# A change to a kernel

A Trainium2 kernel in raw Bass. Each change is traced through the code before it is run; then its result is given, and at the end why.

## The inputs

From the reference program:

~~~python
kernel_name = 'mk_decoder_preln_d1_seqx_r8_b1c0e4'
~~~

The reference program's inputs, by name, type and shape:

~~~text
x: float32 [16, 128, 256]
ctx_2048: float32 [16, 128, 256]
L0_attn_W_qkv: float32 [256, 768]
L0_attn_b_qkv: float32 [768]
L0_attn_W_out: float32 [256, 256]
L0_attn_b_out: float32 [256]
L0_xattn_Wh: float32 [2, 128, 128]
L0_xattn_wg_w: float32 [256, 256]
L0_xattn_wo_w: float32 [256, 256]
L0_xattn_gn_gamma: float32 [256]
L0_xattn_gn_beta: float32 [256]
L0_ffn_W_up: float32 [256, 256]
L0_ffn_W_down: float32 [256, 256]
L0_ffn_W_gate: float32 [8, 256]
L0_ffn_W_expert: float32 [256, 256]
~~~

## The kernel

This version passes the check below. Parts that the changes do not touch are left out, as marked.

~~~python
from contextlib import ExitStack
import concourse.bass as bass
from concourse import mybir
ALU = mybir.AluOpType
ACT = mybir.ActivationFunctionType
F32 = mybir.dt.float32
F32R = mybir.dt.float32r
BF16 = mybir.dt.bfloat16
AX_X = mybir.AxisListType.X
P = 128
LN_EPS = 1e-5
GN_EPS = 1e-3
WINDOW = 64
HEADS = 16
DH = 16
ATT_SCALE = float(DH) ** -0.5
def kernel_body(nc, x, ctx_in, first_in, w_qkv, const_in, weights_in, mask_in, out):
    B, S, D = x.shape
    KT = D // P
    TPC = 2
    NC = B // TPC
    TOK = TPC * P
    NW = S // WINDOW
    PAIRS = HEADS // 2
    ROWS = 2 * DH
    VW = DH + 1
    NU = P // ROWS
    W2 = KT * D
    E = weights_in.shape[1] // KT - 6 * D
    W_EX = KT * (D + E)
    STEPS = NC - 2
    IN_PASS = 2
    PART = (3 * W2 + W_EX) // STEPS
    assert S == P and D == 2 * P and NW == 2 and PART * STEPS == 3 * W2 + W_EX
    with ExitStack() as ctx:
        def sb(name, shape, dt=F32):
            return ctx.enter_context(nc.sbuf_tensor(name, shape, dt))
        def pb(name):
            return ctx.enter_context(nc.psum_tensor(name, [P, 512], F32))
        def sem(name):
            return ctx.enter_context(nc.semaphore(name))
        def pair(name, shape):
            return sb(name + "_hi", shape, F32R), sb(name + "_lo", shape, F32R)
# ... lines 44 to 84 left out
        def norm_set(m):
            return tuple(sb(f"{n}{m}", [P, TPC, w] if w else [P, TPC]) for n, w in
                         (("bn", 6), ("mv", 2), ("ve", 0), ("rs", 0), ("neg_mean", 0), ("shift", 0)))
# ... lines 88 to 97 left out
        def third_of(buffer, n, r):
            return buffer[:, :, :].rearrange("p a b -> p (a b)")[:, n * 2 * D:(n + 1) * 2 * D].rearrange(
                "p (a b) -> p a b", a=r)
        def sixth_of(n, r):
            return w_raw[:, n * 2 * D:(n + 1) * 2 * D].rearrange("p (a b) -> p a b", a=r)
# ... lines 103 to 112 left out
        def v_pair(c):
            if c < 3:
                return v_split[c][0][:, :, :], v_split[c][1][:, :, :]
            if c < 6:
                hi, lo = ((0, 1), (2, 3), (4, 5))[c - 3]
                return third_of(wqkv[hi // 3], hi % 3, KT), third_of(wqkv[lo // 3], lo % 3, KT)
            return wout if c == 6 else (x2nT_0[0][:, :, :], x2nT_0[1][:, :, :])
        def x1nT_of(c):
            if c == NC - 1:
                parts = x1nT_last
            elif c == NC - 2:
                parts = hT
            else:
                parts = x1nT_sets[max(0, c - IN_PASS)]
            return parts[0][:, :, :], parts[1][:, :, :]
# ... lines 128 to 139 left out
        def part_of(packed, first, width):
            return tuple(p.rearrange("p a b -> p (a b)")[:, first:first + KT * width]
                         .rearrange("p (k n) -> p k n", k=KT) for p in (packed[0][:, :, :], packed[1][:, :, :]))
# ... lines 143 to 160 left out
        x1nT_ps, w_ps, qp_ps, vx_ps, sc_ps = map(sem, "x1nT_ps w_ps qp_ps vx_ps sc_ps".split())
        s_ps, pT_ps, pv_ps = map(sem, "s_ps pT_ps pv_ps".split())
        k_sb, q_sb, vt_sb, x1_sb, w_sb, qp_sb, va_sb = map(
            sem, "k_sb q_sb vt_sb x1_sb w_sb qp_sb va_sb".split())
        kp_ps, kp_sb, xf_sb = map(sem, "kp_ps kp_sb xf_sb".split())
        hT_hi, hT_lo, attT_hi, attT_lo, x1nT_hi, x1nT_lo = map(
            sem, "hT_hi hT_lo attT_hi attT_lo x1nT_hi x1nT_lo".split())
        max_sb, sub_sb, exp_sb, pT_sb, rsum_sb, att_sb = map(sem, "max_sb sub_sb exp_sb pT_sb rsum_sb att_sb".split())
        kh_dma, vh_dma = map(sem, "kh_dma vh_dma".split())
# ... lines 170 to 186 left out
        def tiles(ap):
            return ap.rearrange("p (t d) -> p t d", t=TPC)
        def halves(bank, n=512):
            return bank[:, 0:n].rearrange("p (k n) -> p k n", k=KT)
        def gate(engine, c, k, done):
            engine.tensor_tensor(z_full[c % 2][:, k, :], yT[c % 2][:, k, :], wT_all[:, k, c, :],
                                 ALU.mult).then_inc(done, 1)
        def z_lo(engine, c, done):
            engine.tensor_tensor(zT[c % 2][1], z_full[c % 2], zT[c % 2][0].bitcast(F32),
                                 ALU.subtract).then_inc(done, 1)
        VALUE_ORDER = (0, 1, 2, 3, 4, 7, 5, 6)
        SPLIT_ORDER = (0, 1, 2, 4, 7, 5, 3, 6)
        O_BANKS = (o_bank, g_bank[1])
        WAKE = 21
        FILL = 5
# ... lines 202 to 206 left out
            def load_wqkv(m, landed):
                at = slice(m * D, (m + 1) * D)
                sp.dma_start(wqkv_raw[:, :, at], w_dram[:, :, at]).then_inc(landed, 16)
# ... lines 210 to 218 left out
            def spread_keys(c):
                sp.wait_ge(k_sb, c + 1)
                sp.wait_ge(s_ps, c)
                for n in range(P // DH):
                    rows = slice(DH * n, DH * n + DH)
                    sp.dma_start(k_two[rows, :, n % 2, :], kT[rows, :, :]).then_inc(kh_dma, 16)
            def spread_values(c):
                sp.wait_ge(vt_sb, c + 1)
                if c > 0:
                    sp.wait_ge(pv_ps, TPC * c)
                for w in range(NW):
                    for h in range(2):
                        sp.dma_start(v_pairs[WINDOW * h:WINDOW * (h + 1), :, w, h, :, :],
                                     v_tok[WINDOW * w:WINDOW * (w + 1), h, :, :, :]).then_inc(vh_dma, 16)
# ... lines 233 to 260 left out
            def rsqrt(c, mv, ve, rs, ag, pe, ps, eps):
                pool.wait_ge(ag, TPC * (c + 1))
                pool.tensor_tensor(ve[:, :], mv[:, :, 1], eps[:, :], ALU.add).then_inc(pe, 1)
                pool.wait_ge(pe, c + 1)
                pool.tensor_tensor(rs[:, :], ve[:, :], minus_half[:, :], ALU.pow).then_inc(ps, 1)
            def norm1(c):
                rsqrt(c, mv1, ve1, rs1, ag1, pe1, ps1, ln_eps)
                if c < 2:
                    return
                pool.tensor_tensor(neg1[:, :], mv1[:, :, 0], minus_one[:, :], ALU.mult).then_inc(nm1, 1)
                pool.wait_ge(ps1, c + 1)
                pool.wait_ge(nm1, c - 1)
                pool.wait_ge(hT_ps, c)
                for t in range(TPC):
                    pool.tensor_scalar(hn[:, t, :], x_all[:, c, t * D:(t + 1) * D], neg1[:, t:t + 1], rs1[:, t:t + 1],
                                       ALU.add, ALU.mult).then_inc(hn_sb, 1)
            def add_bias(c):
                pool.wait_ge(hn_sb, TPC * (c + 1))
                for t in range(TPC):
                    xt = x_all[:, c, t * D:(t + 1) * D]
                    pool.tensor_tensor(xt, xt, bout_sb, ALU.add).then_inc(xb_sb, 1)
            def split_later(s):
                pool.wait_ge(ld_w, 16)
                raw = w_raw[:, 2 * W2:].rearrange("p (a b) -> p a b", b=PART)[:, s, :]
                pool.tensor_copy(later[0][:, s, :], raw).then_inc(later_hi, 1)
                pool.wait_ge(later_hi, s + 1)
                pool.tensor_tensor(later[1][:, s, :], raw, later[0][:, s, :].bitcast(F32),
                                   ALU.subtract).then_inc(later_lo, 1)
            pool.memset(v_tok[:, :, :, :, DH:VW], 1.0).then_inc(pool_const, 1)
            pool.memset(v_pairs[:, :, :, :, :, :], 0.0).then_inc(pool_const, 1)
            norm1(0)
            norm1(1)
            pool.wait_ge(ld_const, 16)
            for t in range(TPC):
                pool.tensor_copy(bv_two[:, t * D:(t + 1) * D], bv_sb).then_inc(bv_twice, 1)
            pool.wait_ge(ld_wag, 16)
            def split_wag(m):
                raw = w_raw[:, m * W2:(m + 1) * W2].rearrange("p (k n) -> p k n", k=KT)
                pool.tensor_copy(wag[0][:, m], raw).then_inc(wag_hi, 1)
                pool.wait_ge(wag_hi, m + 1)
                pool.tensor_tensor(wag[1][:, m], raw, wag[0][:, m].bitcast(F32), ALU.subtract).then_inc(wag_lo, 1)
            split_wag(0)
            split_wag(1)
            add_bias(0)
            add_bias(1)
            def attention(i):
                if i == 0:
                    norm1(2)
                    add_bias(2)
                else:
                    rsqrt(i - 1, mv2, ve2, rs2, ag2, pe2, ps2, ln_eps)
                if i == 0:
                    pool.wait_ge(gram_sb_done, 1)
                    pool.tensor_copy(gram[0][:, :, :], gram_sb[:, :, :]).then_inc(gram_hi, 1)
                    pool.wait_ge(gram_hi, 1)
                    pool.tensor_tensor(gram[1][:, :, :], gram_sb[:, :, :], gram[0][:, :, :].bitcast(F32),
                                       ALU.subtract).then_inc(gram_lo, 1)
                if i + 3 < NC:
                    norm1(i + 3)
                    add_bias(i + 3)
                if i < STEPS:
                    split_later(i)
            for i in range(NC - 1):
                attention(i)
            def norm2(c):
                rsqrt(c, mv2, ve2, rs2, ag2, pe2, ps2, ln_eps)
            def scale_and_shift(c, tensors, nm, pe, ps, sh, eps):
                _, mv, ve, rs, neg_mean, shift = tensors[c % 2]
                pool.tensor_tensor(ve[:, :], mv[:, :, 1], eps[:, :], ALU.add).then_inc(pe, 1)
                pool.tensor_tensor(neg_mean[:, :], mv[:, :, 0], minus_one[:, :], ALU.mult).then_inc(nm, 1)
                pool.wait_ge(pe, c + 1)
                pool.tensor_tensor(rs[:, :], ve[:, :], minus_half[:, :], ALU.pow).then_inc(ps, 1)
                pool.wait_ge(nm, c + 1)
                pool.wait_ge(ps, c + 1)
                pool.tensor_tensor(shift[:, :], neg_mean[:, :], rs[:, :], ALU.mult).then_inc(sh, 1)
            def norm3(c):
                scale_and_shift(c, norm_o, nm3, pe3, ps3, sh3, gn_eps)
            def norm4(c):
                scale_and_shift(c, norm_x2, nm4, pe4, ps4, sh4, ln_eps)
            def add_moe(c):
                pool.tensor_tensor(x_all[:, c, :], x_all[:, c, :], moe.rearrange("p t d -> p (t d)"),
                                   ALU.add).then_inc(out_sb, 1)
            norm2(6)
            norm2(7)
            pool.wait_ge(ag3, 2)
            norm3(0)
            pool.wait_ge(ag3, 4)
            norm3(1)
            pool.wait_ge(ag3, 6)
            norm3(2)
            pool.wait_ge(ag3, 8)
            norm3(3)
            pool.wait_ge(ag3, 10)
            norm3(4)
            pool.wait_ge(yT_sb, 5)
            gate(pool, 2, 0, z0p_sb)
            pool.wait_ge(ag4, 2)
            norm4(0)
            pool.wait_ge(ag3, 12)
            norm3(5)
            pool.wait_ge(zTd_lo, 2)
            pool.wait_ge(zT_hi, 3)
            z_lo(pool, 2, zTp_lo)
            pool.wait_ge(zT_hi, 4)
            z_lo(pool, 3, zTp_lo)
            pool.wait_ge(ag4, 4)
            norm4(1)
            pool.wait_ge(yT_sb, 9)
            pool.wait_ge(zTp_lo, 1)
            gate(pool, 4, 0, z0p_sb)
            pool.wait_ge(ag4, 6)
            norm4(2)
            pool.wait_ge(ag3, 14)
            norm3(6)
            pool.wait_ge(ag4, 8)
            norm4(3)
            pool.wait_ge(dn_sb, 1)
            pool.wait_ge(moe_sb, 2)
            add_moe(0)
            pool.wait_ge(zT_hi, 5)
            z_lo(pool, 4, zTp_lo)
            pool.wait_ge(moe_sb, 4)
            pool.wait_ge(dn_sb, 2)
            add_moe(1)
            pool.wait_ge(ag3, 16)
            norm3(7)
            pool.wait_ge(zT_hi, 7)
            z_lo(pool, 6, zTp_lo)
            pool.wait_ge(ag4, 10)
            norm4(4)
            pool.wait_ge(dn_sb, 3)
            pool.wait_ge(moe_sb, 6)
            add_moe(2)
            pool.wait_ge(ag4, 12)
            norm4(5)
            pool.wait_ge(moe_sb, 8)
            pool.wait_ge(dn_sb, 4)
            add_moe(3)
            pool.wait_ge(ag4, 14)
            norm4(6)
            pool.wait_ge(moe_sb, 10)
            pool.wait_ge(dn_sb, 5)
            add_moe(4)
            pool.wait_ge(ag4, 16)
            norm4(7)
            pool.wait_ge(dn_sb, 6)
            pool.wait_ge(moe_sb, 12)
            add_moe(5)
        @block.scalar
        def _(act):
            act.dma_start(first_sb[:, :], first_in).then_inc(ld_first, 16)
            act.dma_start(mask_sb[:, :], mask_in).then_inc(ld_mask, 16)
            def copy_out(bank, dst, done):
                act.activation(dst, halves(bank), ACT.Copy).then_inc(done, 1)
            def hT_out(c, bank):
                act.wait_ge(hT_ps, c + 1)
                copy_out(bank, hT[0][:, :, :], hT_hi)
            def k_out(c, bank):
                act.wait_ge(k_ps, c + 1)
                for k in range(KT):
                    last = act.activation(kT[:, k, :], halves(bank)[:, k, :], ACT.Identity,
                                          bias=bqk_sb[:, KT + k:KT + k + 1])
                last.then_inc(k_sb, 1)
            def q_out(c, bank):
                act.wait_ge(q_ps, c + 1)
                for k in range(KT):
                    last = act.activation(qT[:, k, :], halves(bank)[:, k, :], ACT.Identity,
                                          bias=bqk_sb[:, k:k + 1])
                last.then_inc(q_sb, 1)
            def exps(i, j):
                act.wait_ge(sub_sb, NU * i + j + 1)
                p = probs[j]
                act.activation(p[:, :, :, :], p[:, :, :, :], ACT.Exp, scale=ATT_SCALE).then_inc(exp_sb, 1)
            def lay_mask(i, j):
                act.wait_ge(pT_sb, NU * i + j + 1)
                act.activation(u_bank[j][:, :], mask_full[:, :], ACT.Copy).then_inc(mask_laid, 1)
            def probsT_out(i, j):
                act.wait_ge(pT_ps, NU * i + j + 1)
                act.activation(probsT[j][:, :], u_bank[j][:, :], ACT.Copy).then_inc(pT_sb, 1)
            def gate_out(c, bank):
                act.activation(wT_all[:, :, c, :], halves(bank), ACT.Relu).then_inc(w_sb, 1)
            def early_values(c, bank):
                act.wait_ge(vx_ps, c + 1)
                copy_out(bank, v_early[c][:, :, :], va_sb)
            def whole_hi(c, copied):
                act.wait_ge(va_sb, copied)
                whole = v_early[c][:, :, :] if c < len(v_early) else v_all[:, c, :, :]
                act.activation(v_pair(c)[0], whole, ACT.Copy).then_inc(vs_hi, 1)
            def bank_hi(c, bank):
                act.wait_ge(vx_ps, VALUE_ORDER.index(c) + 1)
                act.activation(v_pair(c)[0], halves(bank), ACT.Copy).then_inc(vs_hi, 1)
            def attention(i):
                if 2 <= i < 2 + len(v_early):
                    whole_hi(i - 2, i - 1)
                exps(i, 0)
                k_out(i + 1, g_bank[0])
                exps(i, 1)
                probsT_out(i, 0)
                exps(i, 2)
                q_out(i + 1, g_bank[0])
                probsT_out(i, 1)
                exps(i, 3)
                probsT_out(i, 2)
                probsT_out(i, 3)
                if i + 2 < NC:
                    hT_out(i + 2, u_bank[0])
                if i == 0:
                    act.wait_ge(gram_ps, 1)
                    act.activation(gram_sb[:, :, :], halves(c_bank, KT * P), ACT.Copy).then_inc(gram_sb_done, 1)
                else:
                    act.wait_ge(x1nT_ps, i)
                    copy_out(u_bank[1], x1nT_of(i - 1)[0], x1nT_hi)
                if i < 2:
                    early_values(2 * i, g_bank[0])
                lay_mask(i, 2)
                lay_mask(i, 3)
                if i + 2 < NC:
                    act.wait_ge(hT_lo, i + 3)
                lay_mask(i, 0)
                if i > 0:
                    act.wait_ge(x1nT_lo, i)
                lay_mask(i, 1)
                gated = 0 < i <= IN_PASS
                if gated:
                    act.wait_ge(w_ps, i)
                    gate_out(i - 1, g_bank[0])
                if i > IN_PASS:
                    act.wait_ge(qp_ps, i)
                    copy_out(g_bank[0], qpT[:, :, :], qp_sb)
                if i == 0:
                    early_values(1, g_bank[0])
                act.wait_ge(attT_ps, i + 1)
                copy_out(o_bank, attT[0][:, :, :], attT_hi)
                if gated:
                    act.wait_ge(qp_ps, i)
                    copy_out(g_bank[1], qpT[:, :, :], qp_sb)
            act.wait_ge(zeros_set, 1)
            act.activation(exp_warm[:, :], zeros[:, 0:1], ACT.Exp)
            def wqkv_part(m, landed):
                at = slice(m * D, (m + 1) * D)
                act.wait_ge(landed, 16)
                act.activation(wqkv[0][:, :, at], wqkv_raw[:, :, at], ACT.Copy).then_inc(wqkv_hi, 1)
            wqkv_part(1, ld_wk)
            wqkv_part(0, ld_wq)
            act.wait_ge(mask_ps, 1)
            act.activation(mask_full[:, :], c_bank[:, :], ACT.Copy).then_inc(mask_full_sb, 1)
            act.wait_ge(mask_full_sb, 1)
            hT_out(0, g_bank[0])
            wqkv_part(2, ld_wv)
            act.wait_ge(ld_first, 16)
            k_out(0, g_bank[1])
            act.wait_ge(k_sb, 1)
            act.wait_ge(parity_set, 1)
            act.activation(k_two[:, :, 1, :], kT[:, :, :], ACT.Copy, scale=parity[:, 1:2]).then_inc(first_keys, 1)
            q_out(0, g_bank[0])
            hT_out(1, g_bank[1])
            for i in range(NC - 1):
                attention(i)
            def y_out(c, k, bank):
                act.activation(yT[c % 2][:, k, :], halves(bank)[:, k, :], ACT.Identity, scale=gb_sb[:, k:k + 1],
                               bias=gb_sb[:, KT + k:KT + k + 1]).then_inc(yT_sb, 1)
            def x2n_out(c, t, done):
                rs, shift = norm_x2[c % 2][3], norm_x2[c % 2][5]
                act.activation(x2n[c % 2][:, t, :], x_all[:, c, t * D:(t + 1) * D], ACT.Identity,
                               scale=rs[:, t:t + 1], bias=shift[:, t:t + 1]).then_inc(done, 1)
            def on_out(c, bank):
                rs, shift = norm_o[c % 2][3], norm_o[c % 2][5]
                for t in range(TPC):
                    act.activation(on[c % 2][:, t, :], bank[:, t * D:(t + 1) * D], ACT.Identity,
                                   scale=rs[:, t:t + 1], bias=shift[:, t:t + 1]).then_inc(on_sb, 1)
            def z_hi(c):
                act.activation(zT[c % 2][0], z_full[c % 2], ACT.Copy).then_inc(zT_hi, 1)
            def u_hi(c, bank):
                act.activation(uT[c % 2][0], halves(bank), ACT.Relu).then_inc(uT_hi, 1)
            def exp_out(c):
                act.activation(esec[c % 2][:, :], ldiff[c % 2][:, :], ACT.Exp).then_inc(es_sb, 1)
            def moe_out(c, banks):
                for t, bank in enumerate(banks):
                    act.activation(moe[:, t, :], bank[:, 0:D], ACT.Copy,
                                   scale=rw[c % 2][:, t:t + 1]).then_inc(moe_sb, 1)
            def attT_half(t, bank):
                act.wait_ge(attT_ps, NC + t)
                act.activation(attT[0][:, :, t * P:(t + 1) * P], halves(bank)[:, :, t * P:(t + 1) * P],
                               ACT.Copy).then_inc(attT_hi, 1)
            act.wait_ge(kp_ps, 1)
            copy_out(g_bank[0], kT[:, :, :], kp_sb)
            exps(NC - 1, 0)
            exps(NC - 1, 1)
            probsT_out(NC - 1, 0)
            act.wait_ge(vx_ps, 4)
            copy_out(o_bank, v_all[:, 3, :, :], va_sb)
            exps(NC - 1, 2)
            probsT_out(NC - 1, 1)
            bank_hi(4, g_bank[0])
            exps(NC - 1, 3)
            probsT_out(NC - 1, 2)
            probsT_out(NC - 1, 3)
            bank_hi(7, o_bank)
            attT_half(0, g_bank[0])
            act.wait_ge(x1nT_ps, 7)
            copy_out(u_bank[2], x1nT_of(6)[0], x1nT_hi)
            attT_half(1, u_bank[0])
            bank_hi(5, u_bank[3])
            whole_hi(3, 4)
            act.wait_ge(qp_ps, 7)
            act.wait_ge(sc_ps, 6)
            copy_out(u_bank[1], qpT[:, :, :], qp_sb)
            act.wait_ge(w_ps, 3)
            gate_out(2, g_bank[0])
            act.wait_ge(x1nT_ps, 8)
            copy_out(u_bank[2], x1nT_full, xf_sb)
            act.wait_ge(xf_sb, 1)
            act.activation(x1nT_of(7)[0], x1nT_full, ACT.Copy).then_inc(x1nT_hi, 1)
            act.wait_ge(y_ps, 9)
            bank_hi(6, u_bank[3])
            act.wait_ge(w_ps, 4)
            gate_out(3, u_bank[0])
            act.wait_ge(w_ps, 5)
            gate_out(4, g_bank[0])
            act.wait_ge(sh3, 1)
            on_out(0, o_bank)
            act.wait_ge(w_ps, 6)
            gate_out(5, u_bank[3])
            act.wait_ge(sh3, 2)
            on_out(1, u_bank[1])
            act.wait_ge(yT_ps, 1)
            y_out(0, 0, u_bank[2])
            y_out(0, 1, u_bank[2])
            act.wait_ge(w_ps, 7)
            gate_out(6, u_bank[0])
            act.wait_ge(z1_sb, 1)
            act.wait_ge(o_ps, 4)
            z_hi(0)
            act.wait_ge(sh3, 3)
            on_out(2, c_bank)
            act.wait_ge(yT_ps, 2)
            y_out(1, 0, u_bank[2])
            y_out(1, 1, u_bank[2])
            act.wait_ge(sh3, 4)
            on_out(3, o_bank)
            act.wait_ge(w_ps, 8)
            gate_out(7, u_bank[3])
            act.wait_ge(yT_ps, 3)
            y_out(2, 0, u_bank[2])
            y_out(2, 1, u_bank[2])
            act.wait_ge(sh3, 5)
            on_out(4, g_bank[0])
            act.wait_ge(z1_sb, 2)
            act.wait_ge(o_ps, 5)
            z_hi(1)
            act.wait_ge(z1_sb, 3)
            act.wait_ge(z0p_sb, 1)
            z_hi(2)
            act.wait_ge(yT_ps, 4)
            y_out(3, 0, u_bank[2])
            y_out(3, 1, u_bank[2])
            act.wait_ge(sh4, 1)
            x2n_out(0, 0, x2n0_sb)
            act.wait_ge(z1_sb, 4)
            act.wait_ge(z_ps, 2)
            z_hi(3)
            act.wait_ge(x2nT_ps, 1)
            copy_out(u_bank[3], x2nT[0][0], x2nT_hi)
            act.wait_ge(sh3, 6)
            on_out(5, u_bank[1])
            y_out(4, 0, u_bank[2])
            y_out(4, 1, u_bank[2])
            act.wait_ge(up_ps, 1)
            u_hi(0, u_bank[0])
            act.wait_ge(sh4, 2)
            x2n_out(1, 0, x2n0_sb)
            x2n_out(1, 1, x2na_sb)
            act.wait_ge(yT_ps, 6)
            y_out(5, 0, u_bank[2])
            act.wait_ge(x2nT_ps, 2)
            copy_out(u_bank[3], x2nT[1][0], x2nT_hi)
            act.wait_ge(ld_sb, 1)
            exp_out(0)
            act.wait_ge(sh4, 3)
            x2n_out(2, 0, x2n0_sb)
            act.wait_ge(sh3, 7)
# ... lines 642 to 728 left out
        def _(dve):
            def norm_stats(src, bn, mv, ag):
                for t in range(TPC):
                    dve.bn_stats(bn[:, t, :], src(t))
                dve.drain()
                for t in range(TPC):
                    dve.bn_aggr(mv[:, t, :], bn[:, t, :]).then_inc(ag, 1)
            def normalize(c, src, dst, mv, rs, ps, done):
                dve.wait_ge(ps, c + 1)
                for t in range(TPC):
                    dve.tensor_scalar(dst[:, t, :], src(t), mv[:, t, 0:1], rs[:, t:t + 1],
                                      ALU.subtract, ALU.mult).then_inc(done, 1)
            def x_tile(c):
                return lambda t: x_all[:, c, t * D:(t + 1) * D]
            def lo_of(bank, parts, done):
                dve.tensor_tensor(parts[1][:, :, :], halves(bank), parts[0][:, :, :].bitcast(F32),
                                  ALU.subtract).then_inc(done, 1)
            def hT_split(c, bank):
                dve.wait_ge(hT_hi, c + 1)
                lo_of(bank, hT, hT_lo)
            def soften(i, j):
                bank = u_bank[j][:, :].rearrange("p (g k) -> p g k", k=WINDOW)
                if j == 0:
                    dve.wait_ge(s_ps, i + 1)
                dve.tensor_reduce(rowmax[:, j, :], bank, AX_X, ALU.max).then_inc(max_sb, 1)
                dve.wait_ge(max_sb, NU * i + j + 1)
                dve.tensor_tensor(probs[j][:, :, :, :].rearrange("p u h k -> p (u h) k"), bank,
                                  rowmax[:, j, :].unsqueeze(2).broadcast_to([P, TPC * KT * 2, WINDOW]),
                                  ALU.subtract).then_inc(sub_sb, 1)
# ... lines 758 to 768 left out
            def att_out(i, t, bank):
                o = bank[:, 0:HEADS * VW].rearrange("p (h v) -> p h v", v=VW)
                dve.reciprocal(rsum[:, t, :], o[:, :, DH]).then_inc(rsum_sb, 1)
                dve.wait_ge(rsum_sb, TPC * i + t + 1)
                dve.tensor_tensor(att[:, t, :].rearrange("p (h d) -> p h d", d=DH), o[:, :, 0:DH],
                                  rsum[:, t, :].unsqueeze(2).broadcast_to([P, HEADS, DH]),
                                  ALU.mult).then_inc(att_sb, 1)
            def values_lo(c, whole):
                hi, lo = v_pair(c)
                dve.wait_ge(vs_hi, SPLIT_ORDER.index(c) + 1)
                dve.tensor_tensor(lo, whole, hi.bitcast(F32), ALU.subtract).then_inc(vs_lo, 1)
            def norm1_stats(c):
                if c == 0:
                    dve.wait_ge(ld_x0, 16)
                norm_stats(x_tile(c), bn1, mv1, ag1)
            def norm2(c):
                normalize(c, x_tile(c), x1n, mv2, rs2, ps2, x1n_sb)
            def norm2_stats(c):
                dve.wait_ge(x1_sb, c + 1)
                norm_stats(x_tile(c), bn2, mv2, ag2)
            def add_attention(c, bank):
                dve.wait_ge(y_ps, c + 1)
                dve.wait_ge(xb_sb, TPC * (c + 1))
                dve.tensor_tensor(x_all[:, c, :], bank[:, :], x_all[:, c, :], ALU.add).then_inc(x1_sb, 1)
            def attention(i):
                for j in range(3):
                    soften(i, j)
                if i == 0:
                    dve.wait_ge(ld_x2, 16)
                    norm1_stats(2)
                else:
                    add_attention(i - 1, g_bank[1])
                    norm2_stats(i - 1)
                soften(i, 3)
                if i > 0:
                    norm2(i - 1)
                v_out(i + 1, g_bank[1])
                if 2 <= i < 2 + len(v_early):
                    values_lo(i - 2, v_early[i - 2][:, :, :])
                if i + 2 < NC:
                    hT_split(i + 2, u_bank[0])
                if i > 0:
                    dve.wait_ge(x1nT_hi, i)
                    lo_of(u_bank[1], x1nT_of(i - 1), x1nT_lo)
                for t in range(TPC):
                    dve.wait_ge(pv_ps, TPC * i + t + 1)
                    att_out(i, t, O_BANKS[t])
                if i == 0:
                    dve.wait_ge(ld_x, 16)
                if i + 3 < NC:
                    norm1_stats(i + 3)
                dve.wait_ge(attT_hi, i + 1)
                lo_of(o_bank, attT, attT_lo)
            def norm1(c):
                normalize(c, x_tile(c), hn, mv1, rs1, ps1, hn_sb)
            def wqkv_part(n, m, landed):
                at = slice(m * D, (m + 1) * D)
                dve.wait_ge(landed, 16)
                dve.wait_ge(wqkv_hi, n + 1)
                dve.tensor_tensor(wqkv[1][:, :, at], wqkv_raw[:, :, at], wqkv[0][:, :, at].bitcast(F32),
                                  ALU.subtract).then_inc(wqkv_lo, 1)
# ... lines 830 to 851 left out
            def o_stats(c, bank):
                norm_stats(lambda t: bank[:, t * D:(t + 1) * D], norm_o[c % 2][0], norm_o[c % 2][1], ag3)
            def x2_out(c, bank):
                dve.tensor_tensor(x_all[:, c, :], bank[:, :], x_all[:, c, :], ALU.add).then_inc(x2_sb, 1)
            def x2_stats(c):
                norm_stats(x_tile(c), norm_x2[c % 2][0], norm_x2[c % 2][1], ag4)
            def x2n_out(c, t, done):
                mv, rs = norm_x2[c % 2][1], norm_x2[c % 2][3]
                dve.tensor_scalar(x2n[c % 2][:, t, :], x_all[:, c, t * D:(t + 1) * D], mv[:, t, 0:1], rs[:, t:t + 1],
                                  ALU.subtract, ALU.mult).then_inc(done, 1)
            def u_lo(c, bank):
                dve.scalar_tensor_tensor(out=uT[c % 2][1], in0=halves(bank), scalar=0.0, in1=uT[c % 2][0].bitcast(F32),
                                         op0=ALU.max, op1=ALU.subtract).then_inc(uT_lo, 1)
            def route(c, banks):
                for t, bank in enumerate(banks):
                    dve.max(top[c % 2][:, t, :], bank[:, D:D + E]).then_inc(top_sb, 1)
                dve.wait_ge(top_sb, TPC * (c + 1))
                dve.tensor_tensor(ldiff[c % 2][:, :], top[c % 2][:, :, 1], top[c % 2][:, :, 0],
                                  ALU.subtract).then_inc(ld_sb, 1)
# ... lines 871 to 881 left out
            def add_down(c, bank):
                dve.tensor_tensor(x_all[:, c, :], bank[:, :], x_all[:, c, :], ALU.add).then_inc(dn_sb, 1)
            def add_experts(c, banks):
                for t, bank in enumerate(banks):
                    xt = x_all[:, c, t * D:(t + 1) * D]
                    last = dve.scalar_tensor_tensor(out=xt, in0=bank[:, 0:D], scalar=rw[c % 2][:, t:t + 1], in1=xt,
                                                    op0=ALU.mult, op1=ALU.add)
                last.then_inc(em_sb, 1)
            def add_last_down(t, bank):
                xt = x_all[:, NC - 1, t * D:(t + 1) * D]
                dve.tensor_tensor(xt, bank[:, 0:D], xt, ALU.add).then_inc(last_sb, 1)
            def attT_lo_half(t, bank):
                at = slice(t * P, (t + 1) * P)
                dve.wait_ge(attT_hi, NC + t)
                dve.tensor_tensor(attT[1][:, :, at], halves(bank)[:, :, at], attT[0][:, :, at].bitcast(F32),
                                  ALU.subtract).then_inc(attT_lo, 1)
            def add_half(t, bank):
                xt = x_all[:, NC - 1, t * D:(t + 1) * D]
                dve.wait_ge(y_ps, NC + t)
                dve.wait_ge(xb_sb, TPC * NC)
                dve.tensor_tensor(xt, bank[:, 0:D], xt, ALU.add).then_inc(x1_sb, 1)
            def stats_half(t):
                dve.wait_ge(x1_sb, NC + t)
                dve.bn_stats(bn2[:, t, :], x_all[:, NC - 1, t * D:(t + 1) * D])
# ... lines 906 to 1083 left out
            dve.wait_ge(uT_hi, 6)
            u_lo(5, u_bank[0])
            dve.wait_ge(ex_ps, 6)
            route(5, (u_bank[1], g_bank[0]))
            dve.wait_ge(es_sb, 6)
            weigh(5)
            dve.wait_ge(x2nT_hi, 7)
            lo_of(u_bank[3], x2nT[0], x2nT_lo)
            dve.wait_ge(dn_ps, 6)
            add_down(5, c_bank)
            dve.wait_ge(sh4, 8)
            x2n_out(7, 1, x2nd_sb)
            dve.wait_ge(uT_hi, 7)
            u_lo(6, u_bank[0])
            dve.wait_ge(x2nT_hi, 8)
            lo_of(u_bank[3], x2nT[1], x2nT_lo)
            dve.wait_ge(ex_ps, 7)
            route(6, (u_bank[1], g_bank[0]))
            dve.wait_ge(es_sb, 7)
            weigh(6)
            dve.wait_ge(rw_sb, 7)
            add_experts(6, (u_bank[1], g_bank[0]))
            dve.wait_ge(ex_ps, 8)
            route(7, (g_bank[1], u_bank[2]))
            dve.wait_ge(es_sb, 8)
            weigh(7)
            dve.wait_ge(uT_hi, 8)
            u_lo(7, u_bank[0])
            dve.wait_ge(rw_sb, 8)
            add_experts(7, (g_bank[1], u_bank[2]))
            dve.wait_ge(dn_ps, 7)
            dve.wait_ge(em_sb, 1)
            add_down(6, o_bank)
            dve.wait_ge(em_sb, 2)
            for t, bank in enumerate((c_bank, u_bank[3])):
                dve.wait_ge(dn_ps, NC + t)
                add_last_down(t, bank)
        @block.tensor
        def _(pe):
            def turn(bank, src, done):
                for k in range(KT):
                    for t in range(TPC):
                        last = pe.matmul(bank[:, k * TOK + t * P:k * TOK + t * P + P],
                                         src[:, t, k * P:(k + 1) * P], ident, start=(k == t == 0), stop=True,
                                         is_transpose=True, skip_group_check=True)
                last.then_inc(done, 1)
            def features(bank, w, col, srcT, done, lo=None, of=range(KT)):
                for wn, sn in ((0, 0), (1, 0), (0, 1)):
                    if sn == 1 and lo is not None:
                        pe.wait_ge(*lo)
                    for f in of:
                        for k in range(KT):
                            last = pe.matmul(bank[:, f * TOK:(f + 1) * TOK],
                                             w[wn][:, k, col + f * P:col + (f + 1) * P], srcT[sn][:, k, :],
                                             start=(f == wn == sn == k == 0), stop=(sn == 1 and k == KT - 1),
                                             skip_group_check=True)
                if f == KT - 1:
                    last.then_inc(done, 1)
            def tokens(banks, srcT, w, width, col, done, lo=None, of=range(TPC)):
                for sn, wn in ((0, 0), (0, 1), (1, 0)):
                    if sn == 1 and lo is not None:
                        pe.wait_ge(*lo)
                    for t in of:
                        bank, at = banks[t]
                        for k in range(KT):
                            last = pe.matmul(bank[:, at:at + width], srcT[sn][:, k, t * P:(t + 1) * P],
                                             w[wn][:, k, col:col + width], start=(at == sn == wn == k == 0),
                                             stop=(sn == 1 and k == KT - 1), skip_group_check=True)
                last.then_inc(done, 1)
            def both(bank):
                return (bank, 0), (bank, D)
            def mask_product(bank):
                return pe.matmul(bank[:, :], mask_sel, mask.unsqueeze(1).broadcast_to([P, 512 // WINDOW, WINDOW]),
                                 start=True, stop=False, skip_group_check=True)
            def scores(i):
                if i > 0:
                    pe.wait_ge(mask_laid, NU * i)
                    pe.wait_ge(kh_dma, 16 * (P // DH) * i)
                else:
                    pe.wait_ge(first_keys, 2)
                pe.wait_ge(q_sb, i + 1)
                for t in range(TPC):
                    for k in range(KT):
                        for j in range(NU):
                            rows = slice(ROWS * j, ROWS * (j + 1))
                            for w in range(NW):
                                at = t * P + w * WINDOW
                                last = pe.matmul(
                                    u_bank[j][WINDOW * w:WINDOW * (w + 1), (t * KT + k) * P:(t * KT + k + 1) * P],
                                    qT[rows, k, at:at + WINDOW], k_two[rows, k, :, at:at + WINDOW],
                                    start=False, stop=True, skip_group_check=True)
                last.then_inc(s_ps, 1)
            def turn_probs(i, j):
                pe.wait_ge(exp_sb, NU * i + j + 1)
                for u in range(TPC * KT):
                    last = pe.matmul(u_bank[j][:, u * P:(u + 1) * P],
                                     probs[j][:, u, :, :].rearrange("p h k -> p (h k)"), ident,
                                     start=(u == 0), stop=True, is_transpose=True, skip_group_check=True)
                last.then_inc(pT_ps, 1)
            def values_wait(i):
                pe.wait_ge(pT_sb, NU * (i + 1))
                pe.wait_ge(vh_dma, 16 * 2 * NW * (i + 1))
            def values(i, t, bank):
                for j in range(NU):
                    for k in range(KT):
                        pair = k * NU + j
                        for w in range(NW):
                            at = (t * KT + k) * P + WINDOW * w
                            last = pe.matmul(
                                bank[WINDOW * w:WINDOW * (w + 1), pair * 2 * VW:(pair + 1) * 2 * VW],
                                probsT[j][:, at:at + WINDOW], v_pairs[:, t, w, :, pair, :],
                                start=True, stop=True)
                last.then_inc(pv_ps, 1)
            def attention_turn(bank, i=NC - 1):
                for t in range(TPC):
                    pe.wait_ge(att_sb, TPC * i + t + 1)
                    for k in range(KT):
                        mm = pe.transpose(bank[:, k * TOK + t * P:k * TOK + t * P + P],
                                          att[:, t, k * P:(k + 1) * P], ident)
                mm.then_inc(attT_ps, 1)
            def attention_half(t, bank):
                pe.wait_ge(att_sb, TPC * (NC - 1) + t + 1)
                for k in range(KT):
                    mm = pe.transpose(bank[:, k * TOK + t * P:k * TOK + t * P + P], att[:, t, k * P:(k + 1) * P], ident)
                mm.then_inc(attT_ps, 1)
            def cross_queries(c, bank, lo=None):
                srcT = x1nT_of(c)
                for gn, xn in ((0, 0), (1, 0), (0, 1)):
                    if xn == 1 and lo is not None:
                        pe.wait_ge(*lo)
                    for h in range(KT):
                        last = pe.matmul(bank[:, h * TOK:(h + 1) * TOK], gram[gn][:, h, :], srcT[xn][:, h, :],
                                         start=(gn == xn == h == 0), stop=(xn == 1), skip_group_check=True)
                last.then_inc(qp_ps, 1)
            def cross_keys(bank):
                for h in range(KT):
                    last = pe.matmul(bank[:, h * TOK:(h + 1) * TOK], gram_sb[:, h, :], v_all[:, NC - 1, h, :],
                                     start=True, stop=True)
                last.then_inc(kp_ps, 1)
            def cross_products(c, left, right):
                for t in range(TPC):
                    for h in range(KT):
                        last = pe.matmul(c_bank[:, h * P:(h + 1) * P], left[:, h, t * P:(t + 1) * P],
                                         right[:, h, t * P:(t + 1) * P], start=(c == t == h == 0), stop=True,
                                         skip_group_check=True)
                last.then_inc(sc_ps, 1)
            def cross_scores(c):
                pe.wait_ge(qp_sb, c + 1)
                if c == 0:
                    pe.wait_ge(gram_sb_done, 1)
                if c == 3:
                    pe.wait_ge(ld_ctx, 16)
                cross_products(c, v_all[:, c], qpT)
            def last_cross_scores():
                cross_products(NC - 1, kT, x1nT_full)
            def cross_values(c, bank):
                for h in range(KT):
                    for t in range(TPC):
                        last = pe.matmul(bank[:, h * TOK + t * P:h * TOK + (t + 1) * P],
                                         v_all[:, c, h, t * P:(t + 1) * P], wh_sb[:, h, :], start=True, stop=True)
                last.then_inc(vx_ps, 1)
            def split_lo(c):
                pe.wait_ge(vs_lo, SPLIT_ORDER.index(c) + 1)
            def cross_out(c, bank):
                v = v_pair(c)
                split_lo(c)
                for an, vn in ((0, 0), (0, 1), (1, 0)):
                    if c == 0 and an == 1:
                        pe.wait_ge(aT_lo, 1)
                    for h in range(KT):
                        mm = pe.matmul(bank[:, :].rearrange("p (t h e) -> p t h e", t=TPC, h=KT)[:, :, h, :],
                                       aT[an][:, h, :], v[vn][:, h, :], start=(an == vn == h == 0), stop=(an == 1),
                                       skip_group_check=True)
                mm.then_inc(o_ps, 1)
            def stay_awake(products, bank=c_bank):
                for _ in range(products):
                    pe.matmul(bank[:, 0:KT * P], zeros[:, 0:P], zeros[:, 0:KT * P], start=True, stop=True,
                              skip_group_check=True)
            def attention(i):
                scores(i)
                if i > 1:
                    cross_scores(i - 2)
                pe.wait_ge(hT_hi, i + 2)
                if i == 1:
                    pe.wait_ge(va_sb, 2)
                if 1 < i <= IN_PASS + 1:
                    pe.wait_ge(w_sb, i - 1)
                features(g_bank[0], wqkv, D, hT, k_ps, (hT_lo, i + 2))
                if i == 0:
                    pe.wait_ge(ld_const, 16)
                    pe.wait_ge(mask_full_sb, 1)
                    for h in range(KT):
                        mm = pe.matmul(c_bank[:, h * P:(h + 1) * P], whT_sb[:, h, :], whT_sb[:, h, :],
                                       start=True, stop=True)
                    mm.then_inc(gram_ps, 1)
                if i > 0:
                    pe.wait_ge(wag_lo, 1)
                    pe.wait_ge(attT_hi, i)
                    if i > 1:
                        pe.wait_ge(qp_sb, i - 1)
                    tokens(both(g_bank[1]), attT, wout, D, 0, y_ps, (attT_lo, i))
                turn_probs(i, 0)
                pe.wait_ge(k_sb, i + 2)
                features(g_bank[0], wqkv, 0, hT, q_ps)
                turn_probs(i, 1)
                if i > 0:
                    pe.wait_ge(x1_sb, i)
                tokens(both(g_bank[1]), hT, wqkv, D, 2 * D, v_ps)
                if i < 2:
                    pe.wait_ge(q_sb, i + 2)
                    if i == 0:
                        pe.wait_ge(ld_ctx0, 16)
                    cross_values(2 * i, g_bank[0])
                turn_probs(i, 2)
                turn_probs(i, 3)
                if i + 2 < NC:
                    pe.wait_ge(hn_sb, TPC * (i + 3))
                    pe.wait_ge(pT_sb, NU * i + 1)
                    turn(u_bank[0], hn, hT_ps)
                if i > 0:
                    pe.wait_ge(pT_sb, NU * i + 2)
                    pe.wait_ge(x1n_sb, TPC * i)
                    turn(u_bank[1], x1n, x1nT_ps)
                values_wait(i)
                values(i, 0, O_BANKS[0])
                pe.wait_ge(vt_sb, i + 2)
                values(i, 1, O_BANKS[1])
                gated = 0 < i <= IN_PASS
                if i == 1:
                    pe.wait_ge(va_sb, 3)
                if i == 0:
                    pe.wait_ge(va_sb, 1)
                    cross_values(1, g_bank[0])
                if gated:
                    pe.wait_ge(wag_lo, 2)
                    pe.wait_ge(q_sb, i + 2)
                    pe.wait_ge(x1nT_hi, i)
                    features(g_bank[0], wg, 0, x1nT_of(i - 1), w_ps, (x1nT_lo, i))
                if i > IN_PASS:
                    pe.wait_ge(q_sb, i + 2)
                    pe.wait_ge(x1nT_hi, i)
                    cross_queries(i - 1, g_bank[0], (x1nT_lo, i))
                attention_turn(o_bank, i)
                if gated:
                    if i == 1:
                        pe.wait_ge(gram_lo, 1)
                    cross_queries(i - 1, g_bank[1])
            pe.wait_ge(zeros_set, 1)
            stay_awake(WAKE)
            pe.wait_ge(ld_mask, 16)
            mask_product(c_bank).then_inc(mask_ps, 1)
            for j in range(NU):
                mask_product(u_bank[j])
            pe.wait_ge(ld_first, 16)
            pe.wait_ge(hn_sb, TPC)
            turn(g_bank[0], hn, hT_ps)
            stay_awake(FILL, o_bank)
            pe.wait_ge(wqkv_hi, 1)
            pe.wait_ge(wqkv_lo, 1)
            pe.wait_ge(hT_hi, 1)
            features(g_bank[1], wqkv, D, hT, k_ps, (hT_lo, 1))
            pe.wait_ge(wqkv_lo, 2)
            features(g_bank[0], wqkv, 0, hT, q_ps)
            pe.wait_ge(wqkv_lo, 3)
            tokens(both(o_bank), hT, wqkv, D, 2 * D, v_ps)
            pe.wait_ge(hn_sb, 2 * TPC)
            pe.wait_ge(k_sb, 1)
            turn(g_bank[1], hn, hT_ps)
            for i in range(NC - 1):
                attention(i)
            scores(NC - 1)
            pe.wait_ge(qp_sb, 6)
            cross_keys(g_bank[0])
            pe.wait_ge(attT_hi, 7)
            tokens(both(g_bank[1]), attT, wout, D, 0, y_ps, (attT_lo, 7))
            turn_probs(NC - 1, 0)
            cross_values(3, o_bank)
            turn_probs(NC - 1, 1)
            pe.wait_ge(kp_sb, 1)
            cross_values(4, g_bank[0])
            cross_scores(5)
            turn_probs(NC - 1, 2)
            turn_probs(NC - 1, 3)
            pe.wait_ge(va_sb, 4)
            cross_values(7, o_bank)
            pe.wait_ge(pT_sb, 32)
            pe.wait_ge(vh_dma, 16 * 2 * NW * NC)
            values(NC - 1, 0, u_bank[1])
            pe.wait_ge(x1_sb, 7)
            values(NC - 1, 1, g_bank[1])
            split_lo(4)
            attention_half(0, g_bank[0])
            pe.wait_ge(x1n_sb, 14)
            turn(u_bank[2], x1n, x1nT_ps)
            cross_values(5, u_bank[3])
            attention_half(1, u_bank[0])
            split_lo(7)
            pe.wait_ge(attT_hi, 8)
            tokens([(o_bank, 0)], attT, wout, D, 0, y_ps, (attT_lo, 8), of=(0,))
            pe.wait_ge(attT_hi, 9)
            tokens([(o_bank, 0), (g_bank[1], 0)], attT, wout, D, 0, y_ps, (attT_lo, 9), of=(1,))
            pe.wait_ge(x1nT_hi, 7)
            cross_queries(6, u_bank[1], (x1nT_lo, 7))
            features(g_bank[0], wg, 0, x1nT_of(2), w_ps)
            cross_scores(6)
            pe.wait_ge(x1n_sb, 16)
            turn(u_bank[2], x1n, x1nT_ps)
            split_lo(5)
            cross_values(6, u_bank[3])
            pe.wait_ge(xf_sb, 1)
            last_cross_scores()
            features(u_bank[0], wg, 0, x1nT_of(3), w_ps)
            pe.wait_ge(aT_hi, 1)
            pe.wait_ge(x1_sb, 8)
            cross_out(0, o_bank)
            cross_out(1, u_bank[1])
            pe.wait_ge(w_sb, 3)
            features(g_bank[0], wg, 0, x1nT_of(4), w_ps)
            split_lo(6)
            features(u_bank[3], wg, 0, x1nT_of(5), w_ps)
            cross_out(2, c_bank)
            pe.wait_ge(on_sb, 2)
            turn(u_bank[2], on[0], yT_ps)
            cross_out(3, o_bank)
            pe.wait_ge(w_sb, 4)
            features(u_bank[0], wg, 0, x1nT_of(6), w_ps)
            pe.wait_ge(yT_sb, 2)
            turn(u_bank[2], on[1], yT_ps)
            pe.wait_ge(w_sb, 5)
            cross_out(4, g_bank[0])
            pe.wait_ge(zT_hi, 1)
            pe.wait_ge(later_lo, STEPS)
            pe.wait_ge(x1_sb, 9)
            tokens(both(g_bank[1]), zT[0], wo, D, 0, z_ps, (zTd_lo, 1))
            pe.wait_ge(w_sb, 6)
            pe.wait_ge(x1nT_lo, 8)
            features(u_bank[3], wg, 0, x1nT_of(7), w_ps)
            pe.wait_ge(yT_sb, 4)
            turn(u_bank[2], on[0], yT_ps)
            cross_out(5, u_bank[1])
            cross_out(6, c_bank)
            pe.wait_ge(yT_sb, 6)
            turn(u_bank[2], on[1], yT_ps)
            cross_out(7, o_bank)
            pe.wait_ge(zT_hi, 2)
            tokens(both(g_bank[1]), zT[1], wo, D, 0, z_ps, (zTd_lo, 2))
            pe.wait_ge(yT_sb, 8)
            turn(u_bank[2], on[0], yT_ps)
            pe.wait_ge(x2n0_sb, 1)
            pe.wait_ge(x2nd_sb, 1)
            turn(u_bank[3], x2n[0], x2nT_ps)
            pe.wait_ge(x2_sb, 2)
            tokens(both(g_bank[1]), zT[0], wo, D, 0, z_ps, (zTp_lo, 1))
            pe.wait_ge(x2nT_hi, 1)
            features(u_bank[0], wup, 0, x2nT[0], up_ps, (x2nT_lo, 1))
            pe.wait_ge(on_sb, 12)
            tokens([(g_bank[0], 0), (u_bank[1], 0)], x2nT[0], wex, D + E, 0, ex_ps)
            pe.wait_ge(yT_sb, 10)
            turn(u_bank[2], on[1], yT_ps)
            pe.wait_ge(x2na_sb, 1)
            turn(u_bank[3], x2n[1], x2nT_ps)
            pe.wait_ge(x2_sb, 3)
            tokens(both(g_bank[1]), zT[1], wo, D, 0, z_ps, (zTp_lo, 2))
            pe.wait_ge(x2nT_hi, 2)
            pe.wait_ge(uT_lo, 1)
            features(u_bank[0], wup, 0, x2nT[1], up_ps, (x2nT_lo, 2))
            pe.wait_ge(on_sb, 14)
            tokens(both(c_bank), uT[0], wdn, D, 0, dn_ps, (uT_lo, 1))
            pe.wait_ge(x2na_sb, 2)
            turn(u_bank[3], x2n[0], x2nT_ps)
            pe.wait_ge(moe_sb, 2)
            tokens([(u_bank[1], 0), (g_bank[0], 0)], x2nT[1], wex, D + E, 0, ex_ps)
            pe.wait_ge(dn_sb, 1)
            tokens(both(c_bank), uT[1], wdn, D, 0, dn_ps, (uT_lo, 2))
            pe.wait_ge(yT_sb, 12)
            turn(u_bank[2], on[0], yT_ps)
            pe.wait_ge(x2na_sb, 3)
            turn(u_bank[3], x2n[1], x2nT_ps)
            features(u_bank[0], wup, 0, x2nT[0], up_ps, (x2nT_lo, 3))
            pe.wait_ge(moe_sb, 4)
            tokens([(u_bank[1], 0), (g_bank[0], 0)], x2nT[0], wex, D + E, 0, ex_ps)
            tokens(both(g_bank[1]), zT[0], wo, D, 0, z_ps, (zTp_lo, 3))
            pe.wait_ge(uT_lo, 3)
            features(u_bank[0], wup, 0, x2nT[1], up_ps, (x2nT_lo, 4))
            pe.wait_ge(on_sb, 16)
            turn(u_bank[2], on[1], yT_ps)
            tokens(both(c_bank), uT[0], wdn, D, 0, dn_ps, (uT_lo, 3))
            pe.wait_ge(x2_sb, 5)
            tokens(both(g_bank[1]), zT[1], wo, D, 0, z_ps, (zTd_lo, 3))
            pe.wait_ge(moe_sb, 6)
            tokens([(u_bank[1], 0), (g_bank[0], 0)], x2nT[1], wex, D + E, 0, ex_ps)
            pe.wait_ge(x2nd_sb, 2)
            pe.wait_ge(x2n0_sb, 5)
            turn(u_bank[3], x2n[0], x2nT_ps)
            tokens(both(c_bank), uT[1], wdn, D, 0, dn_ps, (uT_lo, 4))
# ... lines 1479 to 1511 left out
def kernel(**inputs):
# ... lines 1513 to 1534 left out
    def by_half(w):
        return w.reshape(kt, P, -1).transpose(1, 0, 2).reshape(P, -1)
    def columns(v):
        return v.reshape(-1, P).T
    def rows(v):
        return np.broadcast_to(v, (P, v.size))
# ... lines 1541 to 1559 left out
    args = [nc.dram_tensor(n, v.shape, _mybir.dt.from_np(v.dtype), kind="ExternalInput").ap()
            for n, v in arrays.items()]
    args.append(nc.dram_tensor("out_0_dram", a["x"].shape, _mybir.dt.from_np(a["x"].dtype),
# ... lines 1563 to 1567 left out
~~~

## The check

Each version is built for the chip and then run in the instruction-level simulator with its race detector on. The run must end, and the outputs must be finite and agree with the reference within bounds. A version can fail by a data race, a semaphore race, a deadlock, NaN or inf, wrong values, a read of memory that it has not written, or a refusal by the build. The simulator fills memory that was never written with NaN and refuses most reads of bytes that still belong to an earlier tile.

## Change 1, to the kernel above

~~~diff
--- before.py
+++ after.py
@@ -455,9 +455,12 @@
                 exps(i, 0)
                 k_out(i + 1, g_bank[0])
                 exps(i, 1)
-                probsT_out(i, 0)
+                if i == 0:
+                    probsT_out(i, 0)
                 exps(i, 2)
                 q_out(i + 1, g_bank[0])
+                if i > 0:
+                    probsT_out(i, 0)
                 probsT_out(i, 1)
                 exps(i, 3)
                 probsT_out(i, 2)
@@ -1261,8 +1264,6 @@
                               skip_group_check=True)
             def attention(i):
                 scores(i)
-                if i > 1:
-                    cross_scores(i - 2)
                 pe.wait_ge(hT_hi, i + 2)
                 if i == 1:
                     pe.wait_ge(va_sb, 2)
@@ -1282,9 +1283,12 @@
                     if i > 1:
                         pe.wait_ge(qp_sb, i - 1)
                     tokens(both(g_bank[1]), attT, wout, D, 0, y_ps, (attT_lo, i))
-                turn_probs(i, 0)
+                if i == 0:
+                    turn_probs(i, 0)
                 pe.wait_ge(k_sb, i + 2)
                 features(g_bank[0], wqkv, 0, hT, q_ps)
+                if i > 0:
+                    turn_probs(i, 0)
                 turn_probs(i, 1)
                 if i > 0:
                     pe.wait_ge(x1_sb, i)
@@ -1295,6 +1299,8 @@
                         pe.wait_ge(ld_ctx0, 16)
                     cross_values(2 * i, g_bank[0])
                 turn_probs(i, 2)
+                if i > 1:
+                    cross_scores(i - 2)
                 turn_probs(i, 3)
                 if i + 2 < NC:
                     pe.wait_ge(hn_sb, TPC * (i + 3))
~~~

### Trace

1. Hunks in order.
 - ACT `attention(i)`: for i > 0, `probsT_out(i, 0)` moves behind `exps(i, 2)` and `q_out`. It touches u_bank[0], probsT[0], pT_ps, pT_sb.
 - PE: `if i > 1: cross_scores(i - 2)` leaves its place after `scores(i)`. It touches c_bank, v_all, qpT, qp_sb, sc_ps.
 - PE: for i > 0, `turn_probs(i, 0)` moves behind the Q `features(g_bank[0], ...)`. It touches u_bank[0], probs[0], exp_sb, pT_ps.
 - PE: `cross_scores(i - 2)` reappears between `turn_probs(i, 2)` and `turn_probs(i, 3)`.

2. Does the new ACT order deadlock with PE? At i = 1, ACT runs exps 0, k_out(2), exps 1, exps 2, then q_out(2) waiting q_ps >= 3. PE runs scores(1), K features, y tokens, waits `k_sb, i + 2` = 3 (set by k_out(2)), then Q features raise q_ps to 3, with no need of pT. exps(1, 2) needs sub_sb 7, which DVE raises from `soften` 0..2 before `add_attention`. exps(1, 3) needs sub_sb 8; DVE first needs y_ps, which PE issues before the moved turn. Nothing in this cycle waits backward. At i = 6 the same counts shift by 4 per trip.

3. Do pT_ps and pT_sb keep their meaning? The turns still run j = 0, 1, 2, 3, and the copies too, so `pT_ps >= NU * i + j + 1` names the same producer. At i = 0 both sides keep the old order.

4. Is u_bank[0] safe under the later turn? `turn_probs(i, 0)` waits exp_sb 4i+1, which follows the DVE subtraction that reads the bank. `turn(u_bank[0], hn, ...)` still waits `pT_sb, NU * i + 1`. Closed.

5. Can qpT be overwritten before the later cross_scores reads it? At i = 4, PE reads qpT of c = 2 in cross_scores(2), then issues cross_queries(3), whose completion makes qp_ps 4. ACT writes the next qpT only after `act.wait_ge(qp_ps, i)`. The Trainium skill's TensorE page states that matmuls complete in program order, so the read is finished. Closed. c_bank is likewise written only by PE here after `gram_sb_done`.

6. What else did the removed early call supply? `cross_scores(c)` opens with `pe.wait_ge(qp_sb, c + 1)`, so attention(i) used to wait qp_sb >= i-1 before the K features. The wait also meant that ACT had finished `copy_out(g_bank[0], qpT[:, :, :], qp_sb)` of the preceding trip. Who orders that read against the K features now?
 - i = 2: in trip 1 qpT comes from g_bank[1]; the y tokens still wait `qp_sb, i - 1` = 1 for that bank. g_bank[0] held the gate, covered by `w_sb, 1`.
 - i = 3: trip 2 likewise; `w_sb, 2` covers g_bank[0], and qp_sb 2 covers g_bank[1].
 - i = 4: trip 3 has `i > IN_PASS`, so `cross_queries(2, g_bank[0])` fills g_bank[0], and ACT copies from it, making qp_sb 3. The w_sb wait has `1 < i <= IN_PASS + 1`, false at 4.

7. Follow i = 4 on PE: attention_turn(o_bank, 3), then scores(4), then `pe.wait_ge(hT_hi, 6)`, then `features(g_bank[0], wqkv, D, hT, k_ps, (hT_lo, 6))`. The waits before its first matmul are att_sb 7 and 8, mask_laid 16, kh_dma 512, q_sb 5, hT_hi 6.
 - In ACT trip 3, q_out(4) gives q_sb 5, hT_out(5) gives hT_hi 6, and the four lay_mask calls give mask_laid 16. All stand before `act.wait_ge(qp_ps, i)` and the qpT copy.
 - kh_dma comes from spread_keys behind k_sb 5 and s_ps 4, both before the copy too.
 - att_sb comes from DVE behind pv_ps, rsum and PE values, with no ACT instruction after the copy involved.
 - hT_lo 6 is a DVE split from trip 3, also earlier, and is waited only inside the features.
 - `attT_hi, 4` would imply the copy, because ACT issues it after, but PE waits for it only at the y tokens, behind the K features. The `qp_sb, i - 1` wait sits there as well.

8. So PE's first K matmul, with start set, may write g_bank[0] while ACT still reads qp from it. The unordered pair recurs at i = 5 and 6. At the tail, `pe.wait_ge(qp_sb, 6)` precedes cross_keys, so trip 7 is guarded. The Trainium skill's PSUM page says a TensorE write and a ScalarE read of one bank and quadrant together raise a collision error. Does the printed code leave another edge? The SP loop and v_out are partly left out; of the printed SP waits, k_sb and s_ps carry none.

9. Forecast: the missing edge holds on every schedule for a detector that judges ordering, first at i = 4. No hang, no illegal operand and no unwritten read was found. The failure to expect is a data race on g_bank[0] between ACT's qpT copy and PE's K features.

Verdict before the run: it fails with a data race (chance of passing: 4 in 100).

### Result

The version failed with a data race.

~~~text
PsumBankConflict: PSUM bank conflict (core 0): PE WRITE(g_bank0) and the earlier Activation READ(g_bank0) both use PSUM bank 5, partitions 0-31, and nothing orders them: the earlier instruction is Activation instruction #99 and engine PE is only synchronized with Activation instructions through #98.
Prior Instruction I-731 : ACT Activation wait:S[qp_ps]>=3 out=[dt.float32@qpT_set:[[512, 128], [1, 512]]] in=[dt.float32@g_bank0_set:[[512, 128], [1, 512]], 0, 1, 0] func=ActivationFunctionType.Copy  update:S[qp_sb]++1
Current Instruction I-2651 :  PE Matmult wait:S[hT_hi]>=6 out=[dt.float32@g_bank0_set:[[512, 128], [1, 256]]] in=[dt.float32r@hT_hi_set:[[512, 128], [1, 256]], dt.float32r@wqkv_hi_set+256:[[1536, 128], [1, 128]]] start_tensor_calc=True stop_tensor_calc=False tile_size=(128, 128) tile_position=(0, 0) 
~~~

## Trying a fix

Steps 6 to 8 found it: the message's PE Matmult, waiting `hT_hi` >= 6, is the first K-features product at i = 4, and Activation #99, waiting `qp_ps` >= 3, is trip 3's qpT copy out of g_bank[0]. PE is ordered only through #98. The K features need qp_sb >= i - 1 from i = 4 on.

~~~diff
--- before.py
+++ after.py
@@ -1270,4 +1270,6 @@
                 if 1 < i <= IN_PASS + 1:
                     pe.wait_ge(w_sb, i - 1)
+                if i > IN_PASS + 1:
+                    pe.wait_ge(qp_sb, i - 1)
                 features(g_bank[0], wqkv, D, hT, k_ps, (hT_lo, i + 2))
                 if i == 0:
~~~

At i = 4, 5 and 6 PE now waits for qp_sb 3, 4 and 5, each raised by the preceding trip's copy, before it rewrites g_bank[0]. Trips 2 and 3 keep the w_sb wait. The passing kernel waited for the same counts before the K features, so no new cycle arises. The cross scores and probability turns stay where the change put them. The remaining risk is an ordering in left-out lines that the first race hid. Chance of passing: 92 in 100.

The patched version passed the check.

The run confirms that the added wait orders trip 3's copy before trip 4's K features, and that no other fault hides behind it in this check; the patched version was not run on a chip. The patch cures the fault. It gives up only the overlap of the qpT copy with the next K features, which the passing kernel did not have either, and keeps both reorderings. Trips 5 and 6 were not tested apart, and the code shows no other place to mend.

## Why change 1 failed

The deciding rule, in the message and in the Trainium skill's PSUM page, is that two engines on one bank and quadrant need ordering. Before the change, the wait that opens `cross_scores(i - 2)` gave it, ahead of the K features. By that page an overlap on a chip raises a collision error and corrupts reads. Nothing in the failing version excludes the overlap, though whether timing produces it is not run.

The trace in hindsight. The forecast was right, and by the true cause. Step 7 decided it, by finding that none of the waits ahead of the K features implies the ACT copy. Step 2 has one loose phrase: "the same counts shift by 4 per trip". Of the counts it names, only `sub_sb` moves by 4; `k_sb` and `q_ps` move by 1, so at i = 6 they are 8 and 8. The no-deadlock conclusion survives it, and the patched version, which keeps both reorderings, supports it. Step 8 left a doubt over left-out SP lines and `v_out`; the message settles it, since it reports no edge. The recurrence at i = 5 and 6 follows from the code but was not run separately.

To carry over. When a call that opens with a semaphore wait is moved later on its queue, list what that wait also ordered for the instructions it used to precede, and check each trip where a neighbouring conditional wait, such as one limited to `IN_PASS + 1`, no longer applies.
